# A change to a kernel

A Trainium2 kernel in raw Bass. Each change is traced through the code before it is run; then its result is given, and at the end why.

## The inputs

From the reference program:

~~~python
kernel_name = 'mk_flamingo_gated_d1_seqx_r8_1472a2'
~~~

The reference program's inputs, by name, type and shape:

~~~text
x: float32 [4, 256, 256]
ctx_2048: float32 [4, 1601, 256]
g_xattn: float32 [1]
g_ffn: float32 [1]
L0_xattn_Wq: float32 [256, 256]
L0_xattn_bq: float32 [256]
L0_xattn_Wkv: float32 [256, 512]
L0_xattn_bkv: float32 [512]
L0_xattn_Wp: float32 [256, 256]
L0_xattn_bp: float32 [256]
L0_ffn_router_w: float32 [64, 256]
L0_ffn_gate_up_proj: float32 [64, 128, 256]
L0_ffn_down_proj: float32 [64, 256, 64]
L0_ffn_shared_gate_w: float32 [64, 256]
L0_ffn_shared_up_w: float32 [64, 256]
L0_ffn_shared_down_w: float32 [256, 64]
L0_ffn_shared_expert_gate_w: float32 [1, 256]
~~~

## The kernel

This version passes the check below. Parts that the changes do not touch are left out, as marked.

~~~python
from contextlib import ExitStack
import concourse.bass as bass
from concourse import mybir
F32 = mybir.dt.float32
F32R = mybir.dt.float32r
BF16 = mybir.dt.bfloat16
U8 = mybir.dt.uint8
U32 = mybir.dt.uint32
ALU = mybir.AluOpType
ACT = mybir.ActivationFunctionType
AX = mybir.AxisListType
P = 128
D = 256
KD = D // P
H = 16
HD = D // H
NQ = 1024
QT = NQ // P
NK = 6404
KC = 512
NKC = NK // KC
TAIL = NK - NKC * KC
TAILW = TAIL // 4
VT = 4 * (NKC + 1)
PARTS = 3
QR = PARTS * HD
HP = 64
SC = 1024
SCS = [(a, min(SC, NK - a)) for a in range(0, NK, SC)]
NSC = len(SCS)
UNITS = H * QT
STEPS = UNITS // 2
WG = 4
E = 64
I = 64
EG = 4
NEG = E // EG
TOPK = 8
RW = E + 2
ROUND = 1.5 * 2.0 ** 23
LN255 = 5.541263545158426
LN_EPS = 1e-5
QMIN = 1e-8
def last_axis(ap, n):
    return ap.unsqueeze(len(ap.shape)).broadcast_to(list(ap.shape) + [n])
def middle_axis(ap, n):
    return ap.unsqueeze(1).broadcast_to([ap.shape[0], n, ap.shape[1]])
def product(nc, out, stationary, moving, start, stop, **kw):
    (a_hi, a_lo), (b_hi, b_lo) = stationary, moving
    nc.tensor.matmul(out, a_hi, b_hi, start=start, stop=False, **kw)
    nc.tensor.matmul(out, a_hi, b_lo, start=False, stop=False, **kw)
    return nc.tensor.matmul(out, a_lo, b_hi, start=False, stop=stop, **kw)
class Steps:
    def __init__(self, engine, sem, base=0):
        self.engine, self.sem, self.n, self.base = engine, sem, 0, base
    def then(self, instruction):
        instruction.then_inc(self.sem, 1)
        self.n += 1
        self.engine.wait_ge(self.sem, self.base + self.n)
LN_STEPS = 8
BEFORE_LN = 3
VAR_STEP = 3
# ... lines 63 to 83 left out
def projections(nc, io, keep, scratch):
    x, ident, sv, sq, v, kT, qT, heads_in = (keep[n] for n in ("x", "ident", "sv", "sq", "v", "kT", "qT", "heads_in"))
    kT_d, qT_d = scratch
    with ExitStack() as ctx:
        def sb(name, shape, dt=F32):
            return ctx.enter_context(nc.sbuf_tensor(name, shape, dt))
        def psum(name, shape, dt=F32):
            return ctx.enter_context(nc.psum_tensor(name, shape, dt))
        def sem(name):
            return ctx.enter_context(nc.semaphore(name))
        NC = NKC + 1
        ITEMS = NC + 2
        VP = 4 * KC
        VPS = [(a, min(VP, NK - a)) for a in range(0, NK, VP)]
# ... lines 98 to 134 left out
        ctx_in = [sem("ctx_in0"), sem("ctx_in1")]
        consts = sem("consts")
        qsteps = sem("qsteps")
        root = sem("root")
# ... lines 139 to 165 left out
        LK = 5
        ctx_view = io["ctxT"].rearrange("(k p) n -> p k n", p=P)
        @block.sync
        def _(sp):
            def load(c, par, width):
                sp.dma_start(ctxc[:, par, :, 0:width],
                             ctx_view[:, :, bass.ds(c * KC, width)]).then_inc(ctx_in[par], 16)
            def store(n, par, dram, at, width):
                sp.wait_ge(turned_taken, n + 1)
                for half in range(2):
                    dst = dram.rearrange("(g two) r n -> two r g n", two=2)[half]
                    sp.dma_start(dst[:, :, bass.ds(at, width)],
                                 turned[HP * half:HP * half + QR, par, :, 0:width]).then_inc(stored[par], 16)
            sp.dma_start(x[:, :, :], io["x"].rearrange("(t p) d -> p t d", p=P)).then_inc(loaded, 16)
            sp.dma_start(wkv[:, :, :], io["Wkv"].rearrange("(k p) n -> p k n", p=P)).then_inc(w_loaded, 16)
            load(0, 0, KC)
            sp.dma_start(ident[:, :], io["eye"]).then_inc(loaded, 16)
            sp.dma_start(bk[:, :], io["bkv"][:, 0:D].broadcast_to([P, D])).then_inc(w_loaded, 16)
            sp.dma_start(bv[:, :], io["bv"]).then_inc(w_loaded, 16)
            sp.dma_start(wq[:, :, :], io["Wq"].rearrange("(k p) n -> p k n", p=P)).then_inc(wq_loaded, 16)
            load(1, 1, KC)
            sp.dma_start(bq[:, :], io["bq"].broadcast_to([P, D])).then_inc(loaded, 16)
            for c in range(2):
                sp.wait_ge(v_ready, c + 1)
                load(c + 2, c, KC)
            for c in range(2):
                store(c, c, kT_d, c * KC, KC)
            for n in range(2, 4):
                store(n, n % 2, qT_d, (n - 2) * KC, KC)
                sp.wait_ge(v_ready, n + 1)
                load(n + 2, n % 2, KC)
            with sp.Fori(2, NKC // 2 - 1) as i:
                for par in range(2):
                    n = 2 * i + par
                    store(n, par, kT_d, (n - 2) * KC, KC)
                    sp.wait_ge(v_ready, n + 1)
                    load(n + 2, par, KC)
            store(NKC - 2, 0, kT_d, (NKC - 4) * KC, KC)
            sp.wait_ge(v_ready, NKC - 1)
            load(NKC, 0, TAIL)
            for n in range(NKC - 1, ITEMS):
                store(n, n % 2, kT_d, (n - 2) * KC, KC if n < ITEMS - 1 else TAIL)
            sp.wait_ge(stored[0], 32 * (NKC // 2 + 2))
            sp.wait_ge(stored[1], 32 * (NKC // 2 + 1))
            sp.wait_ge(consts, 3)
            for head in range(2):
                sp.dma_start(kT[0:QR, head, :], kT_d[head]).then_inc(heads_in[head], 16)
                sp.dma_start(qT[0:QR, head, :], qT_d[head, :, 0:2 * P]).then_inc(heads_in[head], 16)
        @block.gpsimd
        def _(pool):
            pool.memset(parts[:, :, :, :, :].rearrange("p a b h n -> p (a b h n)").bitcast(U32), 0).then_inc(consts, 1)
            pool.memset(kT[:, :, :].rearrange("p a n -> p (a n)").bitcast(U32), 0).then_inc(consts, 1)
            pool.memset(qT[:, :, :].rearrange("p a n -> p (a n)").bitcast(U32), 0).then_inc(consts, 1)
            def residuals(c, par):
                pool.wait_ge(hi_done, c + 1)
                if not (isinstance(c, int) and c == 0):
                    pool.wait_ge(kparts, c)
                pool.tensor_tensor(kres[:, :, :].rearrange("p i (h e) -> p i h e", h=H),
                                   kq[:, par].rearrange("p i (h e) -> p i h e", h=H),
                                   parts[:, par, :, :, 0:HD], ALU.subtract).then_inc(res_done, 1)
                pool.wait_ge(mid_done, c + 1)
                pool.tensor_tensor(parts[:, par, :, :, 2 * HD:3 * HD],
                                   kres[:, :, :].rearrange("p i (h e) -> p i h e", h=H),
                                   parts[:, par, :, :, HD:2 * HD], ALU.subtract).then_inc(kparts, 1)
            residuals(0, 0)
            residuals(1, 1)
            with pool.Fori(1, NKC // 2) as i:
                for par in range(2):
                    residuals(2 * i + par, par)
            residuals(NKC, 0)
            for n, (a, w) in enumerate(VPS):
                pool.wait_ge(v_shifted, n + 1)
                if n >= 2:
                    pool.wait_ge(v_turned, 4 * (n - 1))
                pool.tensor_scalar(vint[n % 2][:, 1, 0:w], vT[:, 1, a:a + w], -ROUND, 1.0,
                                   ALU.add, ALU.mult).then_inc(v_rounded2, 1)
        @block.scalar
        def _(act):
            act.wait_ge(qsteps, VAR_STEP)
            nc.scalar.activation(ln[:, 1, :], ln[:, 0, :], ACT.Sqrt).then_inc(root, 1)
            for k in range(KD):
                act.wait_ge(hT_turned, k + 1)
                nc.scalar.copy(hT[:, k, :], ptf[:, k * NQ:(k + 1) * NQ]).then_inc(hT_ready, 1)
            def chunk(c, par, width=KC):
                act.wait_ge(kq_ready, c + 1)
                if not (isinstance(c, int) and c < 2):
                    act.wait_ge(turned_ready, c + 1)
                nc.scalar.copy(parts[:, par, :, :, 0:HD],
                               kq[:, par].rearrange("p i (h e) -> p i h e", h=H)).then_inc(hi_done, 1)
                act.wait_ge(v_ready, c + 1)
                for k in range(KD):
                    done = nc.scalar.activation(vT[:, k, bass.ds(c * KC, width)], pv[:, k, 0:width], ACT.Identity,
                                                bias=bv[:, k:k + 1])
                done.then_inc(v_taken, 1)
                act.wait_ge(res_done, c + 1)
                nc.scalar.copy(parts[:, par, :, :, HD:2 * HD],
                               kres[:, :, :].rearrange("p i (h e) -> p i h e", h=H)).then_inc(mid_done, 1)
            def evacuate_item(n, par, uses):
                act.wait_ge(turned_ready, n + 1)
                if not (isinstance(uses, int) and uses == 0):
                    act.wait_ge(stored[par], 32 * uses)
                nc.scalar.copy(turned[:, par, :, :], pt[:, :, :]).then_inc(turned_taken, 1)
            act.wait_ge(w_loaded, 48)
            act.wait_ge(consts, 1)
            chunk(0, 0)
            chunk(1, 1)
            for n in range(3):
                evacuate_item(n, n % 2, n // 2)
            with act.Fori(1, NKC // 2) as i:
                chunk(2 * i, 0)
                evacuate_item(2 * i + 1, 1, i)
                chunk(2 * i + 1, 1)
                evacuate_item(2 * i + 2, 0, i + 1)
            chunk(NKC, 0, TAIL)
            evacuate_item(NKC + 1, 1, NKC // 2)
            evacuate_item(NKC + 2, 0, NKC // 2 + 1)
            for t in range(NC):
                m = min(P, NK // 4 - t * P)
                act.wait_ge(v_turned, t + 1)
                nc.scalar.copy(v[0:m, :, 4 * t:4 * t + 4, :].rearrange("p h b e -> p b h e"),
                               pt[0:m, 2 * (t % 4):2 * (t % 4) + 2, :]
                               .rearrange("p a (b h e) -> p (a b) h e", b=2, h=H)).then_inc(v_kept, 1)
        @block.tensor
        def _(pe):
            def project_k(c, par, width, loads):
                pe.wait_ge(ctx_in[par], 16 * loads)
                if not (isinstance(c, int) and c == 0):
                    pe.wait_ge(k_taken, c)
                for i in range(-(-width // P)):
                    m = min(P, width - i * P)
                    for k in range(KD):
                        mm = nc.tensor.matmul(pk[0:m, i, :], ctxc[:, par, k, i * P:i * P + m], wkv[:, k, 0:D],
                                              start=(k == 0), stop=(k == KD - 1))
                mm.then_inc(k_ready, 1)
            def project_v(c, par, width):
                if not (isinstance(c, int) and c == 0):
                    pe.wait_ge(v_taken, c)
                for n in range(KD):
                    for k in range(KD):
                        mm = nc.tensor.matmul(pv[:, n, 0:width], wkv[:, k, D + n * P:D + (n + 1) * P],
                                              ctxc[:, par, k, 0:width], start=(k == 0), stop=(k == KD - 1))
                mm.then_inc(v_ready, 1)
            def turn(n, par):
                if isinstance(n, int) and n == 0:
                    pe.wait_ge(q_taken, 1)
                else:
                    pe.wait_ge(turned_taken, n)
                if isinstance(n, int) and n < 4:
                    pe.wait_ge(kparts if n < 2 else qparts, n % 2 + 1)
                else:
                    pe.wait_ge(kparts, n - 1)
                for i in range(4):
                    for g in range(H // 2):
                        mm = nc.tensor.transpose(
                            pt[:, g, i * P:(i + 1) * P],
                            parts[:, par, i, 2 * g:2 * g + 2, :].rearrange("p a b -> p (a b)"), identb[:, :])
                mm.then_inc(turned_ready, 1)
            pe.wait_ge(w_loaded, 48)
            project_k(0, 0, KC, 1)
            project_v(0, 0, KC)
            pe.wait_ge(h_ready, 1)
            for k in range(KD):
                for t in range(QT):
                    mm = nc.tensor.transpose(ptf[:, k * NQ + t * P:k * NQ + (t + 1) * P],
                                             h[:, t, k * P:(k + 1) * P], ident[:, :])
                mm.then_inc(hT_turned, 1)
            project_k(1, 1, KC, 1)
            pe.wait_ge(hT_ready, KD)
            pe.wait_ge(wq_loaded, 16)
            for t in range(QT):
                for k in range(KD):
                    mm = nc.tensor.matmul(ptf[:, t * D:(t + 1) * D], hT[:, k, t * P:(t + 1) * P], wq[:, k, :],
                                          start=(k == 0), stop=(k == KD - 1))
            mm.then_inc(q_ready, 1)
            project_v(1, 1, KC)
            turn(0, 0)
# ... lines 342 to 357 left out
            for t in range(NC):
# ... lines 359 to 365 left out
                for b in range(4):
                    for k in range(KD):
                        a = (t % 4) * 4 * P + b
                        mm = nc.tensor.transpose(pt[0:m, 2 * (t % 4) + b // 2, (b % 2) * D + k * P:][:, 0:P],
                                                 vint[n % 2][:, k, a:a + 4 * m - 3:4], identb[:, :])
                mm.then_inc(v_turned, 1)
        @block.vector
        def _(dve):
# ... lines 374 to 377 left out
            def heads(t):
                return t.rearrange("p i (h e) -> p (i h) e", e=HD)
            def quantise(c, par):
                k = Steps(dve, ksteps, LK * c)
# ... lines 382 to 388 left out
                k.then(nc.vector.reciprocal(kinv[:, :], kscale[:, :]))
                k.then(nc.vector.tensor_tensor(heads(kr[:, :, :]), heads(kf[:, :, :]), last_axis(kinv[:, :], HD),
                                               ALU.mult))
                k.then(nc.vector.tensor_scalar(kr[:, :, :], kr[:, :, :], ROUND, ROUND, ALU.add, ALU.subtract))
                if not (isinstance(c, int) and c < 2):
                    dve.wait_ge(res_done, c - 1)
                nc.vector.tensor_tensor(heads(kq[:, par]), heads(kr[:, :, :]), last_axis(kscale[:, :], HD),
                                        ALU.mult).then_inc(kq_ready, 1)
            def v_maxima(c, width=KC):
                dve.wait_ge(v_taken, c + 1)
                nc.vector.tensor_reduce(vm[:, :, bass.ds(c, 1)].rearrange("p k o -> p (k o)"),
                                        vT[:, :, bass.ds(c * KC, width)], AX.X, ALU.max,
                                        apply_absolute_value=True).then_inc(v_max, 1)
            dve.wait_ge(w_loaded, 48)
# ... lines 403 to 411 left out
            nc.vector.tensor_scalar(sq[:, :, :].rearrange("p (g h) j -> p g h j", h=H),
                                    qscale[:, :].rearrange("p (g j h) -> p g h j", g=QT // 2, j=2),
                                    0.25, None, ALU.mult)
            q.then(nc.vector.tensor_tensor(heads(h), heads(h), last_axis(qinv[:, :], HD), ALU.mult))
            for r in range(2):
                dve.wait_ge(turned_ready, r + 1)
                for part in range(PARTS):
                    done = nc.vector.tensor_scalar(
                        parts[:, r, :, :, part * HD:(part + 1) * HD].rearrange("p i h e -> p (i h) e"),
                        heads(h[:, 4 * r:4 * r + 4, :]), ROUND, ROUND, ALU.add, ALU.subtract)
                done.then_inc(qparts, 1)
            v_maxima(0)
            with dve.Fori(1, NKC // 2) as i:
                for par in range(2):
                    quantise(2 * i + par, par)
                    v_maxima(2 * i + par - 1)
            quantise(NKC, 0)
            v_maxima(NKC - 1)
            v_maxima(NKC, TAIL)
            s = Steps(dve, vsteps)
            dve.wait_ge(v_max, NC)
            s.then(nc.vector.tensor_reduce(vcol[:, :], vm[:, :, :], AX.X, ALU.max))
            s.then(nc.vector.tensor_scalar(sv[:, :], vcol[:, :], 1.0 / 127.0, QMIN, ALU.mult, ALU.max))
            s.then(nc.vector.reciprocal(vinv[:, :], sv[:, :]))
            for n, (a, w) in enumerate(VPS):
                for k in (1, 0):
                    done = nc.vector.tensor_scalar(vT[:, k, a:a + w], vT[:, k, a:a + w], vinv[:, k:k + 1], ROUND,
                                                   ALU.mult, ALU.add)
                done.then_inc(v_shifted, 1)
                dve.wait_ge(v_shifted, n + 1)
                if n >= 2:
                    dve.wait_ge(v_turned, 4 * (n - 1))
                nc.vector.tensor_scalar(vint[n % 2][:, 0, 0:w], vT[:, 0, a:a + w], ROUND, None,
                                        ALU.subtract).then_inc(v_rounded, 1)
def attention(nc, keep, scratch):
    ident, sq, o, sums, v, kT, qT, heads_in = (keep[n] for n in ("ident", "sq", "o", "sums", "v", "kT", "qT", "heads_in"))
    kT_d, qT_d = scratch
    LOOP = 8
    LAG_T, LAG_PV = 2, 3
    with ExitStack() as ctx:
        def sb(name, shape, dt=F32):
            return ctx.enter_context(nc.sbuf_tensor(name, shape, dt))
        def psum(name, shape, dt=F32):
            return ctx.enter_context(nc.psum_tensor(name, shape, dt))
        def sem(name):
            return ctx.enter_context(nc.semaphore(name))
        s = sb("s", [P, 2, NK])
        e8 = sb("e8", [P, 2, NK], U8)
        words = sb("words", [P, 2, NKC + 1, P], U32)
        pT = sb("pT", [P, 2, VT, P], BF16)
        smax = sb("smax", [P, 2, NSC])
        nmax = sb("nmax", [P, 2])
        bias = sb("bias", [P, 2])
        ps = psum("ps", [P, 2, SC])
        pw = psum("pw", [P, 3, KC])
        po = psum("po", [P, KC])
        scored = sem("scored")
        copied = sem("copied")
        max_ready = sem("max_ready")
        bias_ready = sem("bias_ready")
        exped = sem("exped")
        turned = sem("turned")
        wordsd = sem("wordsd")
        unpacked = sem("unpacked")
        weighed = sem("weighed")
        o_taken = sem("o_taken")
        pool_passed = sem("pool_passed")
        sqf = sq[:, :, :].rearrange("p s j -> p (s j)")
        block = ctx.enter_context(nc.Block())
        def first(n):
            return isinstance(n, int) and n < 2
        @block.sync
        def _(sp):
            def load_heads(st, par, head, group):
                if not first(st):
                    sp.wait_ge(scored, 2 * NSC * (st - 1))
                sp.dma_start(kT[0:QR, par, :],
                             kT_d[bass.ds(head, 1)].rearrange("o r n -> (o r) n")).then_inc(heads_in[par], 16)
                sp.dma_start(qT[0:QR, par, :],
                             qT_d[bass.ds(head, 1), :, bass.ds(group * 2 * P, 2 * P)]
                             .rearrange("o r n -> (o r) n")).then_inc(heads_in[par], 16)
            load_heads(2, 0, 2, 0)
            load_heads(3, 1, 3, 0)
            with sp.Fori(2, STEPS // 2) as i:
                group, hp = i // (H // 2), i % (H // 2)
                load_heads(2 * i, 0, 2 * hp, group)
                load_heads(2 * i + 1, 1, 2 * hp + 1, group)
            for par in range(2):
                sp.wait_ge(heads_in[par], 32 * (STEPS // 2))
        @block.tensor
        def _(pe):
            def scores(u, par, j, early, c):
                a, w = SCS[c]
                n = NSC * u + c
                if not (early and u == 0 and c < 2):
                    pe.wait_ge(copied, n - 1)
                if c == 1 and not (early and u < LAG_T + 1):
                    pe.wait_ge(wordsd, WG * (u - LAG_T))
                for b in range(a, a + w, KC):
                    m = min(KC, a + w - b)
                    mm = nc.tensor.matmul(ps[:, buffer(j, c), b - a:b - a + m], qT[:, par, j * P:(j + 1) * P],
                                          kT[:, par, b:b + m], start=True, stop=True)
                mm.then_inc(scored, 1)
            def buffer(j, c):
                return (NSC * j + c) % 2
            def turn(w_, j, g, early):
                if g == 0:
                    pe.wait_ge(exped, w_ + 1)
                if g < WG - 1:
                    if not early:
                        pe.wait_ge(wordsd, WG * (w_ - 1) + g + 1)
                    out = pw[:, g, :]
                else:
                    out = ps[:, buffer(j, NSC - 1), KC:2 * KC]
                ew = e8[:, j, :].bitcast(F32)
                for t in range(4 * g, min(4 * g + 4, NKC + 1)):
                    m = min(P, NK // 4 - t * P)
                    mm = nc.tensor.transpose(out[0:m, (t % 4) * P:(t % 4 + 1) * P], ew[:, t * P:t * P + m],
                                             ident[:, :])
                mm.then_inc(turned, 1)
            def weigh(w_, k, head, g, early):
                j = k % 2
                if g == 0:
                    if not (early and w_ == 0):
                        pe.wait_ge(o_taken, w_)
                pe.wait_ge(unpacked, WG * w_ + g + 1)
                for t in range(16 * g, min(16 * g + 16, VT)):
                    m = min(P, NK // 4 - (t // 4) * P)
                    mm = nc.tensor.matmul(po[:, 0:HD], pT[0:m, j, t, :],
                                          v[0:m, bass.ds(head, 1), t, :].rearrange("p o e -> p (o e)"),
                                          start=(t == 0), stop=(t == VT - 1))
                if g == WG - 1:
                    mm.then_inc(weighed, 1)
            def unit(i, k, early=False):
                u, par, j = 4 * i + k, k // 2, k % 2
                turns = not early or u >= LAG_T
                weighs = not early or u >= LAG_PV
                kv = (k - LAG_PV) % 4
                head = (u - LAG_PV) // 2 % H
                if j == 0:
                    pe.wait_ge(heads_in[par], 32 * (i + 1))
                for c in range(NSC):
                    scores(u, par, j, early, c)
                    if turns and c < WG - 1:
                        turn(u - LAG_T, j, c, early and u == LAG_T)
                    if turns and c == NSC - 1:
                        turn(u - LAG_T, j, WG - 1, early)
                    if weighs and 3 <= c <= 5:
                        weigh(u - LAG_PV, kv, head, c - 3, early)
                    if weighs and c == 5:
                        weigh(u - LAG_PV, kv, head, WG - 1, early)
            for k in range(4):
                unit(0, k, True)
            with pe.Fori(1, UNITS // 4) as i:
                for k in range(4):
                    unit(i, k)
            pe.wait_ge(copied, NSC * UNITS)
            for u in range(UNITS, UNITS + LAG_PV):
                if u < UNITS + LAG_T:
                    for g in range(WG):
                        if g == WG - 1 and u > UNITS:
                            pe.wait_ge(wordsd, WG * (u - LAG_T))
                        turn(u - LAG_T, u % 2, g, False)
                w_ = u - LAG_PV
                for g in range(WG):
                    weigh(w_, w_ % 4, w_ // 2 % H, g, False)
        @block.scalar
        def _(act):
            def exp(u, j, early):
                act.wait_ge(bias_ready, u + 1)
                if not early:
                    act.wait_ge(turned, WG * (u - 1))
                nc.scalar.activation(e8[:, j, :], s[:, j, :], ACT.Exp, bias=bias[:, j:j + 1],
                                     scale=sqf[:, bass.ds(u, 1)], accum_out=sums[:, bass.ds(u, 1)]).then_inc(exped, 1)
            def take_words(w_, j, early):
                if not early:
                    act.wait_ge(unpacked, WG * (w_ - 1))
                for g in range(WG):
                    act.wait_ge(turned, WG * w_ + g + 1)
                    if g < WG - 1:
                        nc.scalar.copy(words[:, j, 4 * g:4 * g + 4, :].rearrange("p t q -> p (t q)"),
                                       pw[:, g, :].bitcast(U32)).then_inc(wordsd, 1)
                    else:
                        nc.scalar.copy(words[0:TAILW, j, NKC, :],
                                       ps[0:TAILW, (NSC * j + NSC - 1) % 2, KC:KC + P].bitcast(U32)).then_inc(wordsd, 1)
            exp(0, 0, True)
            exp(1, 1, True)
            take_words(0, 0, True)
            exp(2, 0, False)
            take_words(1, 1, True)
            exp(3, 1, False)
            for u in range(4, LOOP):
                take_words(u - 2, u % 2, False)
                exp(u, u % 2, False)
            with act.Fori(1, UNITS // LOOP) as i:
                for k in range(LOOP):
                    take_words(LOOP * i + k - 2, k % 2, False)
                    exp(LOOP * i + k, k % 2, False)
            for j in range(2):
                take_words(UNITS - 2 + j, j, False)
        @block.gpsimd
        def _(pool):
            def unpack(w_, j, early):
                if not early:
                    pool.wait_ge(weighed, w_ - 1)
                for g in range(WG):
                    pool.wait_ge(wordsd, WG * w_ + g + 1)
                    pool.sem_inc(pool_passed, 1)
                    m, a, b = (P, 4 * g, 4 * g + 4) if g < WG - 1 else (TAILW, NKC, NKC + 1)
                    nc.gpsimd.tensor_scalar(
                        pT[0:m, j, 4 * a:4 * b, :].rearrange("p (t b) q -> p t b q", b=4),
                        words[0:m, j, a:b, :].bitcast(U8).rearrange("p t (q b) -> p t b q", b=4),
                        1.0, 0.0, ALU.mult, ALU.add).then_inc(unpacked, 1)
            for w_ in range(LOOP):
                unpack(w_, w_ % 2, w_ < 2)
            with pool.Fori(1, UNITS // LOOP) as i:
                for k in range(LOOP):
                    unpack(LOOP * i + k, k % 2, False)
        @block.vector
        def _(dve):
            def take_o(w_):
                dve.wait_ge(weighed, w_ + 1)
                nc.vector.tensor_copy(o[:, bass.ds(w_ * HD, HD)], po[:, 0:HD]).then_inc(o_taken, 1)
            def unit(u, j, early):
                if not (early and u < 2):
                    dve.wait_ge(exped, u - 1)
                for c, (a, w) in enumerate(SCS):
                    dve.wait_ge(scored, NSC * u + c + 1)
                    nc.vector.tensor_scalar(s[:, j, a:a + w], ps[:, (NSC * j + c) % 2, 0:w], 1.0, None,
                                            ALU.mult, ALU.max, accum_out=smax[:, j, c:c + 1]).then_inc(copied, 1)
                dve.wait_ge(copied, NSC * (u + 1))
                nc.vector.tensor_reduce(nmax[:, j:j + 1], smax[:, j, :], AX.X, ALU.max, negate=True).then_inc(max_ready, 1)
                if not (early and u < LAG_PV):
                    take_o(u - LAG_PV)
                dve.wait_ge(max_ready, u + 1)
                nc.vector.tensor_scalar(bias[:, j:j + 1], nmax[:, j:j + 1], sqf[:, bass.ds(u, 1)], LN255,
                                        ALU.mult, ALU.add).then_inc(bias_ready, 1)
            for u in range(LOOP):
                unit(u, u % 2, True)
            with dve.Fori(1, UNITS // LOOP) as i:
                for k in range(LOOP):
                    unit(LOOP * i + k, k % 2, False)
            for w_ in range(UNITS - LAG_PV, UNITS):
                take_o(w_)
def ffn(nc, io, keep):
    x, ident, sv, o, sums = keep["x"], keep["ident"], keep["sv"], keep["o"], keep["sums"]
    with ExitStack() as ctx:
        def sb(name, shape, dt=F32):
            return ctx.enter_context(nc.sbuf_tensor(name, shape, dt))
        def psum(name, shape, dt=F32):
            return ctx.enter_context(nc.psum_tensor(name, shape, dt))
        def sem(name):
            return ctx.enter_context(nc.semaphore(name))
# ... lines 665 to 688 left out
        PIECE, WP = 2 * EG * I, KD + 1
# ... lines 690 to 734 left out
        NU = (NEG + 1) * QT
        LAG_T, LAG_D = 2, 3
        SPLIT_AT = (3, 4, 5)
        @block.sync
        def _(sp):
            for dst, src in ((wp[:, :, :], io["Wp"].rearrange("(k p) n -> p k n", p=P)),
                             (bp[:, :], io["bp"].broadcast_to([P, D])),
                             (gates[:, 0:1], io["g_xattn"].broadcast_to([P, 1])),
                             (gates[:, 1:2], io["g_ffn"].broadcast_to([P, 1])),
                             (router[:, :, :], io["router"].rearrange("(k p) n -> p k n", p=P))):
                sp.dma_start(dst, src).then_inc(loaded, 16)
            def load(g, par):
                sp.dma_start(weights[:, par, 0:KD, :], io["gate_up"][bass.ds(g, 1)].rearrange("o (k p) n -> p (o k) n", p=P))\
                  .then_inc(w_in[par], 16)
                sp.dma_start(weights[:, par, KD, :].rearrange("p (k n) -> p k n", k=2),
                             io["down"][bass.ds(g, 1)].rearrange("o (k p) n -> p (o k) n", p=P)).then_inc(w_in[par], 16)
            load(0, 0)
            load(1, 1)
            with sp.Fori(1, NEG // 2) as i:
                for par in range(2):
                    g = 2 * i + par
                    sp.wait_ge(w_split, WP * (g - 1))
                    load(g, par)
            sp.wait_ge(w_split, WP * (NEG - 1))
            sp.dma_start(weights[:, 0, 0:KD, 0:2 * I],
                         io["shared_gate_up"].rearrange("(k p) n -> p k n", p=P)).then_inc(w_in[0], 16)
            sp.dma_start(weights[0:I, 0, KD, 0:D], io["shared_down"]).then_inc(w_in[0], 16)
            out = io["out"].rearrange("(t p) d -> p t d", p=P)
            for half in range(2):
                sp.wait_ge(y_ready, half + 1)
                sp.dma_start(out[:, 4 * half:4 * half + 4, :], y[:, 4 * half:4 * half + 4, :]).then_inc(out_done, 16)
            sp.wait_ge(out_done, 32)
        @block.tensor
        def _(pe):
            def turn_rows(src):
                for k in range(KD):
                    for t in range(QT):
                        mm = nc.tensor.transpose(wide[:, k * NQ + t * P:k * NQ + (t + 1) * P],
                                                 src[:, t, k * P:(k + 1) * P], ident[:, :])
                    mm.then_inc(turned, 1)
            pe.wait_ge(loaded, 16 * 5)
            pe.wait_ge(o_ready, 1)
# ... lines 777 to 779 left out
            for t in range(QT):
                for k in range(KD):
                    mm = nc.tensor.matmul(pacc[:, t, :], xT[:, k, t * P:(t + 1) * P], wps[:, k, :],
                                          start=(k == 0), stop=(k == KD - 1))
            mm.then_inc(proj, 1)
            pe.wait_ge(h_ready, 1)
            turn_rows(on)
            pe.wait_ge(hT_ready, KD)
            pe.wait_ge(router_split, 2)
            for t in range(QT):
                for k in range(KD):
                    mm = product(nc, pat[:, t // 4, (t % 4) * P:(t % 4) * P + RW],
                                 [h[:, k, t * P:(t + 1) * P] for h in (hT_hi, hT_lo)],
                                 [r[:, k, :] for r in (router_hi, router_lo)], start=(k == 0), stop=(k == KD - 1))
            mm.then_inc(routed, 1)
            def gate_up(n, g, g_par, t, early, width=2 * EG * I):
                if t == 0:
                    pe.wait_ge(w_split, WP * g + KD)
                if not (early and n < 2):
                    pe.wait_ge(gu_done, n - 1)
                for k in range(KD):
                    mm = product(nc, pgu[:, t % 2, 0:width], [h[:, k, t * P:(t + 1) * P] for h in (hT_hi, hT_lo)],
                                 [w[:, g_par, k, 0:width] for w in (weights_hi, weights_lo)],
                                 start=(k == 0), stop=(k == KD - 1))
                mm.then_inc(gu_ready, 1)
            def turn(n, b, early, width=EG * I):
                pe.wait_ge(a_ready, n + 1)
                if not (early and n < 2):
                    pe.wait_ge(aT_ready, n - 1)
                for k in range(-(-width // P)):
                    m = min(P, width - k * P)
                    mm = nc.tensor.transpose(pat[0:m, b, k * P:(k + 1) * P], act_in[:, b, k * P:k * P + m], ident[:, :])
                mm.then_inc(a_turned, 1)
            def add(n, b, g, t, g_par, width=EG * I):
                if t == 0:
                    pe.wait_ge(w_split, WP * (g + 1))
                pe.wait_ge(aT_ready, n + 1)
                for k in range(-(-width // P)):
                    m = min(P, width - k * P)
                    mm = product(nc, pacc[:, t, :], [a[0:m, b, k * P:(k + 1) * P] for a in (aT_hi, aT_lo)],
                                 [w[0:m, g_par, KD, k * D:(k + 1) * D] for w in (weights_hi, weights_lo)],
                                 start=False, stop=False, skip_group_check=True)
                mm.then_inc(added, 1)
            def group(base, g, g_par, early, last=False):
                for t in range(QT):
                    n = base + t
                    gate_up(n, g, g_par, t, early, 2 * I if last else 2 * EG * I)
                    if not (early and n < LAG_T):
                        turn(n - LAG_T, t % 2, early, I if last and t >= LAG_T else EG * I)
                    if not (early and n < LAG_D):
                        same = t >= LAG_D
                        add(n - LAG_D, (t - LAG_D) % 2, g if same else g - 1, (t - LAG_D) % QT,
                            g_par if same else 1 - g_par, I if last and same else EG * I)
            pe.wait_ge(share_ready, 1)
            group(0, 0, 0, True)
# ... lines 835 to 845 left out
        def _(act):
# ... lines 847 to 850 left out
            def split_weights(g, par, piece):
                if piece == 0:
                    act.wait_ge(w_in[par], 32 * (g // 2 + 1))
                    if not (isinstance(g, int) and g < 2):
                        act.wait_ge(gu_ready, QT * (g - 1))
                if piece == KD and not (isinstance(g, int) and g < 2):
                    act.wait_ge(added, QT * (g - 1))
                nc.scalar.copy(weights_hi[:, par, piece, :], weights[:, par, piece, :]).then_inc(w_hi, 1)
# ... lines 859 to 873 left out
            def tanh(n, b, early, width=EG * I):
                act.wait_ge(gu_ready, n + 1)
                if not (early and n < 2):
                    act.wait_ge(gl_ready, n - 1)
                nc.scalar.activation(th[:, b, 0:width], pgu[:, b, 0:width], ACT.Tanh, scale=0.5).then_inc(th_ready, 1)
            def take(n, b, early, width=EG * I):
                act.wait_ge(a_turned, n + 1)
                if not (early and n < 2):
                    act.wait_ge(added, n - 1)
                m, w = (P, width) if width > P else (width, P)
                nc.scalar.copy(aT_hi[0:m, b, 0:w], pat[0:m, b, 0:w]).then_inc(aT_high, 1)
            def unit(n, g, par, t):
                tanh(n, t % 2, False)
                take(n - 2, t % 2, False)
                if t in SPLIT_AT:
                    split_weights(g + 1, 1 - par, SPLIT_AT.index(t))
# ... lines 890 to 903 left out
            for n in range(NEG * QT, NU + 2):
                if n < NU:
                    tanh(n, n % 2, False, I)
                take(n - 2, n % 2, False, I if n - 2 >= NEG * QT else EG * I)
        @block.gpsimd
        def _(pool):
            def weigh(n, b, t, col, early, experts=EG):
                pool.wait_ge(gu_done, n + 1)
                if not (early and n < 2):
                    pool.wait_ge(a_turned, n - 1)
                w = experts * I
                nc.gpsimd.tensor_tensor(act_in[:, b, 0:w].rearrange("p (e i) -> p e i", e=experts),
                                        gu[:, b, 0:w].rearrange("p (e i) -> p e i", e=experts),
                                        last_axis(share[:, t, bass.ds(col, experts)], I), ALU.mult).then_inc(a_ready, 1)
            def rest_of(par, piece, g):
                pool.wait_ge(w_hi, WP * g + piece + 1)
                nc.gpsimd.tensor_tensor(weights_lo[:, par, piece, :], weights[:, par, piece, :],
                                        weights_hi[:, par, piece, :].bitcast(F32), ALU.subtract).then_inc(w_split, 1)
            def group(g, par, early=False):
                for t in range(QT):
                    weigh(QT * g + t, t % 2, t, EG * g, early)
                    if t in SPLIT_AT and not early:
                        rest_of(1 - par, SPLIT_AT.index(t), g + 1)
            for g in range(2):
                for piece in range(WP):
                    rest_of(g, piece, g)
            pool.wait_ge(share_ready, 1)
            group(0, 0, True)
            group(1, 1)
            with pool.Fori(1, NEG // 2) as i:
                for par in range(2):
                    group(2 * i + par, par)
            for t in range(QT):
                weigh(NEG * QT + t, t % 2, t, E, False, 1)
        @block.vector
        def _(dve):
# ... lines 940 to 942 left out
            rs = rsum[:, :].rearrange("p (g h j) -> p g j h", h=H, j=2)
            ov = o[:, :].rearrange("p (g h j d) -> p g j h d", h=H, j=2, d=HD)
            for t in range(QT):
                done = nc.vector.tensor_tensor(on[:, t, :].rearrange("p (h d) -> p h d", h=H), ov[:, t // 2, t % 2],
                                               last_axis(rs[:, t // 2, t % 2], HD), ALU.mult)
            done.then_inc(o_ready, 1)
            dve.wait_ge(proj, 1)
# ... lines 950 to 985 left out
            def times(n, b, early, width=EG * I):
                dve.wait_ge(th_ready, n + 1)
                if not (early and n < 1):
                    dve.wait_ge(gu_done, n)
                nc.vector.scalar_tensor_tensor(gl[:, b, 0:width], th[:, b, 0:width], 1.0, pgu[:, b, 0:width],
                                               ALU.add, ALU.mult).then_inc(gl_ready, 1)
                dve.wait_ge(gl_ready, n + 1)
                if not (early and n < 2):
                    dve.wait_ge(a_ready, n - 1)
                nc.vector.tensor_tensor(gu[:, b, 0:width], gl[:, b, 0:width], pgu[:, b, width:2 * width],
                                        ALU.mult).then_inc(gu_done, 1)
            def rest_of(n, b, early, width=EG * I):
                dve.wait_ge(aT_high, n + 1)
                if not (early and n < 2):
                    dve.wait_ge(added, n - 1)
                m, w = (P, width) if width > P else (width, P)
                nc.vector.tensor_tensor(aT_lo[0:m, b, 0:w], pat[0:m, b, 0:w], aT_hi[0:m, b, 0:w].bitcast(F32),
                                        ALU.subtract).then_inc(aT_ready, 1)
# ... lines 1004 to 1011 left out
            for n in range(NEG * QT, NU + 2):
                if n < NU:
                    times(n, n % 2, False, I)
                rest_of(n - 2, n % 2, False, I if n - 2 >= NEG * QT else EG * I)
            dve.wait_ge(added, NU)
            for half in range(2):
# ... lines 1018 to 1020 left out
def program(nc, io):
    with ExitStack() as ctx:
        def sb(name, shape, dt=F32):
            return ctx.enter_context(nc.sbuf_tensor(name, shape, dt))
        keep = {
            "x": sb("x", [P, QT, D]),
            "ident": sb("ident", [P, P]),
            "sq": sb("sq", [P, STEPS, 2]),
            "sv": sb("sv", [P, KD]),
            "v": sb("v", [P, H, VT, HD], BF16),
            "kT": sb("kT", [P, 2, NK], BF16),
            "qT": sb("qT", [P, 2, 2 * P], BF16),
            "heads_in": [ctx.enter_context(nc.semaphore(f"heads_in{j}")) for j in range(2)],
            "o": sb("o", [P, UNITS * HD]),
            "sums": sb("sums", [P, UNITS]),
        }
        scratch = (nc.dram_tensor("kT_parts", (H, QR, NK), BF16, kind="Internal").ap(),
                   nc.dram_tensor("qT_parts", (H, QR, NQ), BF16, kind="Internal").ap())
# ... lines 1039 to 1041 left out
def kernel(**inputs):
# ... lines 1043 to 1065 left out
    for name, a in arrays.items():
        feed[f"in_{name}"] = np.ascontiguousarray(a)
        io[name] = nc.dram_tensor(f"in_{name}", a.shape, mybir.dt.from_np(a.dtype), kind="ExternalInput").ap()
    io["out"] = nc.dram_tensor("out_x", (NQ, D), F32, kind="ExternalOutput").ap()
# ... lines 1070 to 1073 left out
~~~

## The check

Each version is built for the chip and then run in the instruction-level simulator with its race detector on. The run must end, and the outputs must be finite and agree with the reference within bounds. A version can fail by a data race, a semaphore race, a deadlock, NaN or inf, wrong values, a read of memory that it has not written, or a refusal by the build. The simulator fills memory that was never written with NaN and refuses most reads of bytes that still belong to an earlier tile.

## Change 1, to the kernel above

~~~diff
--- before.py
+++ after.py
@@ -455,6 +455,7 @@
             return ctx.enter_context(nc.psum_tensor(name, shape, dt))
         def sem(name):
             return ctx.enter_context(nc.semaphore(name))
+        vh = sb("vh", [P, 2, VT, HD], BF16)
         s = sb("s", [P, 2, NK])
         e8 = sb("e8", [P, 2, NK], U8)
         words = sb("words", [P, 2, NKC + 1, P], U32)
@@ -465,6 +466,7 @@
         ps = psum("ps", [P, 2, SC])
         pw = psum("pw", [P, 3, KC])
         po = psum("po", [P, KC])
+        v_in = [sem("v_in0"), sem("v_in1")]
         scored = sem("scored")
         copied = sem("copied")
         max_ready = sem("max_ready")
@@ -490,14 +492,26 @@
                 sp.dma_start(qT[0:QR, par, :],
                              qT_d[bass.ds(head, 1), :, bass.ds(group * 2 * P, 2 * P)]
                              .rearrange("o r n -> (o r) n")).then_inc(heads_in[par], 16)
+            def load_v(st, par, head):
+                if not first(st):
+                    sp.wait_ge(weighed, 2 * (st - 1))
+                sp.dma_start(vh[:, par].rearrange("p t d -> p (t d)"),
+                             v[:, bass.ds(head, 1)].rearrange("p o t d -> p (o t d)")).then_inc(v_in[par], 16)
+            load_v(0, 0, 0)
             load_heads(2, 0, 2, 0)
+            load_v(1, 1, 1)
             load_heads(3, 1, 3, 0)
+            load_v(2, 0, 2)
             with sp.Fori(2, STEPS // 2) as i:
                 group, hp = i // (H // 2), i % (H // 2)
                 load_heads(2 * i, 0, 2 * hp, group)
+                load_v(2 * i - 1, 1, (2 * hp + H - 1) % H)
                 load_heads(2 * i + 1, 1, 2 * hp + 1, group)
+                load_v(2 * i, 0, 2 * hp)
+            load_v(STEPS - 1, 1, H - 1)
             for par in range(2):
                 sp.wait_ge(heads_in[par], 32 * (STEPS // 2))
+                sp.wait_ge(v_in[par], 16 * (STEPS // 2))
         @block.tensor
         def _(pe):
             def scores(u, par, j, early, c):
@@ -529,16 +543,16 @@
                     mm = nc.tensor.transpose(out[0:m, (t % 4) * P:(t % 4 + 1) * P], ew[:, t * P:t * P + m],
                                              ident[:, :])
                 mm.then_inc(turned, 1)
-            def weigh(w_, k, head, g, early):
-                j = k % 2
+            def weigh(w_, k, loads, g, early):
+                par, j = k // 2, k % 2
                 if g == 0:
+                    pe.wait_ge(v_in[par], 16 * loads)
                     if not (early and w_ == 0):
                         pe.wait_ge(o_taken, w_)
                 pe.wait_ge(unpacked, WG * w_ + g + 1)
                 for t in range(16 * g, min(16 * g + 16, VT)):
                     m = min(P, NK // 4 - (t // 4) * P)
-                    mm = nc.tensor.matmul(po[:, 0:HD], pT[0:m, j, t, :],
-                                          v[0:m, bass.ds(head, 1), t, :].rearrange("p o e -> p (o e)"),
+                    mm = nc.tensor.matmul(po[:, 0:HD], pT[0:m, j, t, :], vh[0:m, par, t, :],
                                           start=(t == 0), stop=(t == VT - 1))
                 if g == WG - 1:
                     mm.then_inc(weighed, 1)
@@ -547,7 +561,7 @@
                 turns = not early or u >= LAG_T
                 weighs = not early or u >= LAG_PV
                 kv = (k - LAG_PV) % 4
-                head = (u - LAG_PV) // 2 % H
+                loads = i + 1 if k >= LAG_PV else i
                 if j == 0:
                     pe.wait_ge(heads_in[par], 32 * (i + 1))
                 for c in range(NSC):
@@ -557,9 +571,9 @@
                     if turns and c == NSC - 1:
                         turn(u - LAG_T, j, WG - 1, early)
                     if weighs and 3 <= c <= 5:
-                        weigh(u - LAG_PV, kv, head, c - 3, early)
+                        weigh(u - LAG_PV, kv, loads, c - 3, early)
                     if weighs and c == 5:
-                        weigh(u - LAG_PV, kv, head, WG - 1, early)
+                        weigh(u - LAG_PV, kv, loads, WG - 1, early)
             for k in range(4):
                 unit(0, k, True)
             with pe.Fori(1, UNITS // 4) as i:
@@ -574,7 +588,7 @@
                         turn(u - LAG_T, u % 2, g, False)
                 w_ = u - LAG_PV
                 for g in range(WG):
-                    weigh(w_, w_ % 4, w_ // 2 % H, g, False)
+                    weigh(w_, w_ % 4, w_ // 4 + 1, g, False)
         @block.scalar
         def _(act):
             def exp(u, j, early):
~~~

### Trace

1. Hunks in order.
- New SBUF tensor `vh` [P, 2, VT, HD] BF16.
- New semaphores `v_in0`, `v_in1`.
- Sync queue: `load_v` copies `v[:, head]` to `vh[:, par]` by DMA, waits on `weighed`, adds 16 to `v_in[par]`; calls are interleaved with `load_heads`; final waits on `v_in`.
- `weigh`: takes `loads`, waits on `v_in[par]` at g == 0, moving operand becomes `vh[0:m, par, t, :]`.
- `unit`: `loads = i + 1 if k >= LAG_PV else i`, passed to both `weigh` calls.
- Epilogue: `loads = w_ // 4 + 1`.

2. Constants: NKC = 12, TAIL = 260, TAILW = 65, VT = 52, NSC = 7, UNITS = 128, STEPS = 64, NK // 4 = 1601.

3. Space, bytes per partition. Kept: x 8192, ident 512, sq 512, sv 8, v 16·52·16·2 = 26624, kT 25616, qT 1024, o 8192, sums 512, total 71192. Attention: s 51232, e8 12808, words 13312, pT 26624, smax 56, nmax 8, bias 8, total 104048. `vh` adds 2·52·16·2 = 3328. The sum is 178568, about 174 KiB, some 34 KiB below the roughly 208 KiB usable on trn2.

4. Operand legality. The DMA is BF16 to BF16, so no cast, on the sync queue, over 128 partitions, one contiguous run of 832 elements each. The head offset moves within a partition row, and dim 0 stays the partition. The matmul operand `vh[0:m, par, t, :]` has shape [m, 16] and is static. Both are legal.

5. Which bytes does the new DMA read? Source: `v[:, bass.ds(head, 1)]`, all 128 partitions and all 52 values of t. The only printed writer of `v` is in `projections`:
`m = min(P, NK // 4 - t * P)` and `nc.scalar.copy(v[0:m, :, 4 * t:4 * t + 4, :]...)` for t in range(13).
- t = 0..11: 1601 − 128·t is at least 193, so m = 128.
- t = 12: 1601 − 1536 = 65, so m = 65.

Partitions 65..127 of `v[:, :, 48:52, :]` are therefore not written by this copy.

6. Does a clear cover them? The GpSimd block of `projections` holds three memsets: `parts`, `kT`, `qT`, each adding 1 to `consts`. The waits are `consts, 3` and `consts, 1`, which those three account for. None names `v`. The printed parts of the vector block write `sq`, `h`, `parts`, `vm`, `sv`, `vT`, `vint`. A few lines of that block and of `program` are left out. On the printed lines the tail of `v` has no writer.

7. Did the earlier code touch these bytes? The old matmul read `v[0:m, head, t, :]` with `m = min(P, NK // 4 - (t // 4) * P)`, which is 65 for t = 48..51, exactly the written part. The new matmul keeps that m, so the arithmetic never consumes the tail. The DMA does: `load_v(0, 0, 0)`, the first instruction of the attention sync queue and without any wait, reads 63 partitions × 4 × 16 elements of head 0 that nothing wrote. This is a read of unwritten memory, on every schedule. If the simulator only carried the NaN fill into `vh[65:128, par, 48:52]`, it would stay there unread; the check, however, lists the read itself as a failure.

8. Is the written part of `v` complete before that DMA? `v_kept` belongs to the `projections` block and `load_v(0, 0, 0)` waits on nothing. The ordering rests on the block boundary at the end of `projections`; the calls of `projections` and `attention` sit in the left-out lines of `program`, so it is left undecided here.

9. Slot and head mapping. Unit w_ uses kv = w_ % 4, so par = (w_ % 4) // 2 = st % 2 with st = w_ // 2. The head needed is st % 16.
- Prologue: st 0, 1, 2 load heads 0, 1, 2 into par 0, 1, 0.
- i = 2: hp = 2; st 3 gets (4 + 15) % 16 = 3, st 4 gets 4.
- i = 8: hp = 0; st 15 gets 15, st 16 gets 0.
- i = 31: hp = 7; st 61 gets 29 % 16 = 13, st 62 gets 14; after the loop st 63 gets 15.

All match st % 16.

10. Do the `v_in` waits name the right load? Load st is number st // 2 + 1 = w_ // 4 + 1 on its parity. For u = 4i + k, w_ = u − 3. With k = 3, w_ = 4i and loads = i + 1. With k = 0..2, w_ = 4(i − 1) + 1..3 and loads = i. At u = 3, w_ = 0 waits for `v_in0` ≥ 16; at u = 5, w_ = 2 waits for `v_in1` ≥ 16. Epilogue w_ = 125, 126, 127 give 32, so 512. Even st 0..62 make 32 loads and odd st 1..63 make 32; the final wait 16·32 = 512 agrees.

11. Overwrite of `vh[:, par]`. Load st replaces step st − 2, read by w_ = 2st − 4 and 2st − 3. The wait `weighed ≥ 2(st − 1)` means w_ up to 2st − 3 have signalled, on the last matmul of g = 3. The Trainium skill, "TensorE: Matmul & The Clock Gate", states that matmuls end in program order, so the earlier reads are done too. For st = 2 the value is 2, covering w_ 0 and 1. That wait closes the hazard.

12. Can two DMAs share `v_in[par]` in flight? Load st issues only after weigh 2st − 3, which follows the tensor engine's wait for the full 16·loads of load st − 2. One DMA per semaphore at a time, each behind the wait on the previous value.

13. Deadlock? Sync order: v0, heads2, v1, heads3, v2, heads4, v3, heads5.
- `load_heads(2)` needs scored ≥ 14, units 0 and 1, which weigh nothing. v1 follows; it is first needed in unit 5.
- `load_heads(3)` needs scored ≥ 28; unit 3 weighs w_ 0 with v0 only.
- v2 needs weighed ≥ 2, reached in unit 4, which needs heads 2, already issued.
- heads4 needs scored ≥ 42, unit 5, using v1. v3 needs weighed ≥ 4, unit 6, using heads 3 and v1.
- In general v(st) waits for unit 2st, whose heads(st) precede it in the queue, and is needed in unit 2st + 3; heads(st + 2) behind it is needed in unit 2st + 4.
- v63 needs weighed ≥ 124, unit 126, and is used in the epilogue at w_ = 126.

Every wait is met by work issued earlier, so no cycle forms.

14. Weighing. Space, legality, head mapping, semaphore counts and progress all close. The one open fault is the full-partition DMA read of `v`, whose rows 65..127 at t = 48..51 have no printed writer; it comes at the first new instruction, on every schedule. The block-boundary ordering of step 8 is only undecided and ranks below it. A pass would need the DMA read of unwritten bytes to be tolerated or a clear in unseen lines. The forecast is a failure by a read of unwritten memory.

Verdict before the run: it reads memory that it has not written, or goes out of bounds (chance of passing: 27 in 100).

### Result

The version read memory that it had not written, or went out of bounds.

~~~text
RuntimeError: Attempt to read data for sbuf tensor v (id: 10) accessed memory that's partially uninitialized
~~~

## Trying a fix

Step 7 found this fault: the message's partially uninitialized tensor `v` is the source in `load_v`, with partitions 65..127 at t = 48..51 unwritten. Splitting the copy at `4 * NKC` and `TAILW` loads exactly what `weigh` reads and needs no clear in `projections`; `v_in` counts must become 32.

~~~diff
--- before.py
+++ after.py
@@ -496,6 +496,7 @@
                 if not first(st):
                     sp.wait_ge(weighed, 2 * (st - 1))
-                sp.dma_start(vh[:, par].rearrange("p t d -> p (t d)"),
-                             v[:, bass.ds(head, 1)].rearrange("p o t d -> p (o t d)")).then_inc(v_in[par], 16)
+                for m, a, b in ((P, 0, 4 * NKC), (TAILW, 4 * NKC, VT)):
+                    sp.dma_start(vh[0:m, par, a:b, :].rearrange("p t d -> p (t d)"),
+                                 v[0:m, bass.ds(head, 1), a:b, :].rearrange("p o t d -> p (o t d)")).then_inc(v_in[par], 16)
             load_v(0, 0, 0)
             load_heads(2, 0, 2, 0)
@@ -512,5 +513,5 @@
             for par in range(2):
                 sp.wait_ge(heads_in[par], 32 * (STEPS // 2))
-                sp.wait_ge(v_in[par], 16 * (STEPS // 2))
+                sp.wait_ge(v_in[par], 32 * (STEPS // 2))
         @block.tensor
         def _(pe):
@@ -547,5 +548,5 @@
                 par, j = k // 2, k % 2
                 if g == 0:
-                    pe.wait_ge(v_in[par], 16 * loads)
+                    pe.wait_ge(v_in[par], 32 * loads)
                     if not (early and w_ == 0):
                         pe.wait_ge(o_taken, w_)
~~~

The two copies read 128 partitions at t = 0..47 and 65 at t = 48..51, all written by the `v` copy. Each load adds 32, each wait asks for the full 32 per load, and the last count is 1024 as for `heads_in`. The next load still waits on `weighed`, so no foreign increment fills the count. What remains is a fault the first one hid, such as ordering at the block boundary, or trouble with the extra dynamic DMA; both look unlikely. Chance of passing: 88 in 100.

The patched version passed the check.

The run confirms that two copies per load, over exactly the written ranges, with `v_in` counted in 32s, pass the check; the patched version was not run on a chip. The patch cures the fault: no DMA reads the unwritten bytes any more. It adds no wait and keeps `vh` and its double buffering, at the price of a second DMA per load. A clear of the tail in `projections`, ordered before the ScalarE copies, would be the other place.

## Why change 1 failed

The rule comes from the message: a `dma_start` whose SBUF source range includes unwritten bytes is refused, whether or not anything consumes them. Before the change the matmul's slice `v[0:m, ...]` stopped at the written partitions. Only the checker objects: by the code, `weigh` reads `vh[0:m, par, t, :]` with m = 65 there, so stale bytes on a chip would reach no result (not run).

The trace in hindsight. Step 7 decided it, on the count of step 5 and the three memsets of step 6. The list in step 6 of what the printed vector block writes omits `kinv`, `kr`, `kq`, `vcol` and `vinv`, none of which is `v`. Step 6 rested partly on left-out lines; the message shows that no clear of the whole tail of `v` there precedes the read. The doubt in step 7 is settled: the simulator refuses the DMA read itself instead of carrying NaN into `vh`. Step 8 rested on left-out lines of `program`; the patched version keeps `load_v(0, 0, 0)` without a wait and the race detector raised nothing, which settles the check and not the chip. Step 12 counted one DMA per semaphore at a time; the patched version has two in flight, which is sound because each wait asks for the full 32 of every load so far, and the next load on that semaphore is issued only after `weighed` shows that the previous one was waited for and used.

To carry over. When a change reads a tensor through a new copy or DMA, compare the whole range that it reads, in partitions and along the row, with what the writers covered. The ragged last tile, where the earlier reader stopped at `0:m`, is the usual gap. Either split the copy at that slice and raise the semaphore counts with it, or clear the gap, with the clear ordered before the new read and, where it overlaps the real writer's bytes, before that writer too.
